# A change to a kernel

A Trainium2 kernel in Tile for eight cores. Each change is traced through the code before it is run; then its result is given, and at the end why.

## The inputs

From the reference program:

~~~python
kernel_name = 'mk_pixart_seq_d1_seqx_r4_4d4d7d'
~~~

The reference program's inputs, by name, type and shape, before any split over the cores:

~~~text
x: bfloat16 [4, 1024, 256]
cond_1024: bfloat16 [4, 256]
ctx_768: bfloat16 [4, 77, 192]
L0_xcond_ln1_w: bfloat16 [256]
L0_xcond_ln1_b: bfloat16 [256]
L0_xcond_g1_w: bfloat16 [256, 256]
L0_xcond_g1_b: bfloat16 [256]
L0_xcond_b1_w: bfloat16 [256, 256]
L0_xcond_b1_b: bfloat16 [256]
L0_xcond_ln2_w: bfloat16 [256]
L0_xcond_ln2_b: bfloat16 [256]
L0_xcond_g2_w: bfloat16 [256, 256]
L0_xcond_g2_b: bfloat16 [256]
L0_xcond_b2_w: bfloat16 [256, 256]
L0_xcond_b2_b: bfloat16 [256]
L0_xcond_sa_wq: bfloat16 [256, 1024]
L0_xcond_sa_wkv: bfloat16 [256, 2048]
L0_xcond_sa_wo: bfloat16 [1024, 256]
L0_xcond_sa_bo: bfloat16 [256]
L0_xcond_ca_lnc_w: bfloat16 [192]
L0_xcond_ca_lnc_b: bfloat16 [192]
L0_xcond_ca_wq: bfloat16 [256, 1024]
L0_xcond_ca_wkv: bfloat16 [192, 2048]
L0_xcond_ca_wo: bfloat16 [1024, 256]
L0_xcond_ca_bo: bfloat16 [256]
L0_xcond_ff_w1: bfloat16 [256, 1024]
L0_xcond_ff_b1: bfloat16 [1024]
L0_xcond_ff_w2: bfloat16 [1024, 256]
L0_xcond_ff_b2: bfloat16 [256]
~~~

## The kernel

This version passes the check below. Parts that the changes do not touch are left out, as marked.

~~~python
import contextlib
import ml_dtypes
import numpy as np
import concourse.bass as bass
import concourse.tile as tile
from concourse import mybir
from concourse.replica_groups import get_cc_xor_peer_info
F32 = mybir.dt.float32
BF = mybir.dt.bfloat16
FH = mybir.dt.float16
AF = mybir.ActivationFunctionType
ALU = mybir.AluOpType
# ... lines 13 to 15 left out
MC = 77
GROUPS = [list(range(8))]
# ... lines 18 to 31 left out
def _tok_order(t):
    return np.ascontiguousarray(t.reshape(32, 2, 128, 4).transpose(0, 1, 3, 2).reshape(32, 1024))
class Step:
    def __init__(self, fn, pe, posts, deps, acc, S, group, last, late):
        self.late = late
        self.fn, self.pe, self.posts, self.deps = fn, pe, posts, deps
        self.acc, self.S, self.group, self.last = acc, S, group, last
        self.done = False
        self.pe_end = self.ready = 0.0
class Order:
# ... lines 42 to 49 left out
        self.units, self.fill = [], []
        self.log = []
    def add(self, fn, pe=0.0, posts=(), deps=(), acc=0, S=0, group=None, last=True, unit=False, late=False):
        st = Step(fn, pe, [p if isinstance(p, list) else [(p,)] for p in posts], list(deps), acc, S, group, last, late)
        (self.units if unit else self.fill).append(st)
        return st
    def start(self, st):
        t = self.t
        for d in st.deps:
            d, after_pe = d if isinstance(d, tuple) else (d, False)
            if not d.done:
                return None
            t = max(t, (d.pe_end if after_pe else d.ready) + self.HOP)
        for objs, k in ((self.accs, st.acc), (self.Ss, st.S)):
            n = self.n_acc if objs is self.accs else 3
            for o in objs[len(objs) - n:len(objs) - n + k]:
                if o[0] is None:
                    return None
                t = max(t, o[0] + 0.06)
        if st.posts and not st.S:
            t = max(t, min(self.free[alt[0][0]] for alt in st.posts[0]) - 1.2 - st.pe)
        return t
    def emit(self, st, t):
        if st.pe and self.idle and t - self.t > 0.3:
            self.idle(int((t - self.t - 0.1) / 0.14))
        end = t + st.pe
        if st.pe:
            self.t = end
        new = []
        for objs, k in ((self.accs, st.acc), (self.Ss, st.S)):
            for _ in range(k):
                objs.append([None])
                new.append(objs[-1])
        if st.group is not None:
            st.group.extend(new)
            new = st.group if st.last else []
        if not st.posts and st.last:
            for o in new:
                o[0] = end
        picks = []
        at = end + self.HOP
        for i, alts in enumerate(st.posts):
            best = None
            for alt in alts:
                x = at
                for j, (e, c) in enumerate(alt):
                    x = max(x, self.free[e]) + c + self.HOP
                y = x + (2.0 if len(alts) > 1 and self.units and any(e == "A" for e, _ in alt) else 0.0)
                if best is None or y < best[0]:
                    best = (y, alt)
            alt = best[1]
            picks.append(alts.index(alt))
            for j, (e, c) in enumerate(alt):
                at = max(at, self.free[e]) + c
                self.free[e] = at
                if len(new) == len(st.posts) > 1:
                    if j == 0:
                        new[i][0] = at
                elif i == 0 and j == 0:
                    for o in new:
                        o[0] = at
                at += self.HOP
        st.pe_end, st.ready, st.done = end, at, True
        self.log.append((t, end, at))
        st.fn(*[p for p, a in zip(picks, st.posts) if len(a) > 1])
    def run_units(self):
        while self.units or any(st.group and not st.last for st in self.fill):
# ... lines 117 to 120 left out
    def step(self, ok):
# ... lines 122 to 126 left out
        for st in self.fill:
# ... lines 128 to 130 left out
            if best is None or t < best[0] - 0.05:
                best = (t, st)
            if t <= self.t + 0.02:
                break
        if self.units:
            t = self.start(self.units[0])
            if t is not None and (best is None or t <= best[0]):
                return self.emit(self.units.pop(0), t)
        assert best is not None, "no step can start"
        self.fill.remove(best[1])
        self.emit(best[1], best[0])
class Chunk:
    def __init__(self, name, t0, n):
        self.name, self.t0, self.n = name, t0, n
        self.nt = n // 128
        self.per = 512 // n
def kernel(tc, ins, outs):
    nc = tc.nc
    out = outs[0]
    pid = nc.sync.partition_id()
    h = pid % 2
    own0 = h * 512
    par0 = (1 - h) * 512
# ... lines 154 to 161 stand in the diff
    idb_d = nc.inline_tensor(np.eye(128).astype(ml_dtypes.bfloat16), name="ident_b")
    def G(n):
        return ins[P_ + n]
    with contextlib.ExitStack() as st:
        sb = st.enter_context(tc.tile_pool(name="sb", bufs=1))
        wk = st.enter_context(tc.tile_pool(name="wk", bufs=2))
        banks = contextlib.ExitStack()
        ps = banks.enter_context(tc.tile_pool(name="ps", bufs=3, space=PSUM))
        pa = banks.enter_context(tc.tile_pool(name="pa", bufs=2, space=PSUM))
        xt = sb.tile([128, 8, 256], BF, name="xt")
        x3 = ins["x"][0]
        sm = sb.tile([32, 128], BF, name="sm")
        nc.vector.memset(sm[:], 0.0)
        eps = sb.tile([128, 1], F32, name="eps")
# ... lines 176 to 183 stand in the diff
        def ld_row(eng, t, r, k, src, w=128):
            eng.dma_start(t[r:r + k, 0:w], src.rearrange("(a b) -> a b", b=w))
        nc.sync.dma_start(xt[:, 0:4, :], x3[bass.ds(par0, 512), :].rearrange("(p j) d -> p j d", j=4))
        identh = sb.tile([128, 128], FH, name="identh")
        identb = sb.tile([128, 128], BF, name="identb")
        nc.scalar.dma_start(identb[:], idb_d[:, :])
        ld_row(nc.scalar, sm, 0, 2, ins["cond_1024"][0])
        ld_row(nc.scalar, sm, 2, 2, G("ln1_w"))
        ld_row(nc.gpsimd, sm, 4, 2, G("ln1_b"))
        ld_row(nc.gpsimd, sm, 6, 2, G("g1_b"))
        ld_row(nc.scalar, sm, 8, 2, G("b1_b"))
        nc.gpsimd.dma_start(identh[:], idf_d[:, :])
        ld(nc.sync, gw["g1_w"][:], G("g1_w"))
        ld(nc.sync, gw["b1_w"][:], G("b1_w"))
        nc.scalar.preload_act_table_set("natural_log_exp_and_others")
        nc.sync.dma_start(xt[:, 4:8, :], x3[bass.ds(own0, 512), :].rearrange("(p j) d -> p j d", j=4))
        wkv = sb.tile([128, 2, 2, 512], BF, name="wkv")
        nc.sync.dma_start(wkv[:, 0, :, :], G("sa_wkv")[:, bass.ds(own0, 512)].rearrange("(k p) m -> p k m", p=128))
        wq = sb.tile([128, 2, 512], BF, name="wq")
        ld(nc.sync, wq[:], G("sa_wq"))
        tab = sb.tile([128, 2, 1024], FH, name="tab", tag="tab")
        td = tab_d[:, :].rearrange("(t p) n -> p t n", p=128)
# ... lines 206 to 213 stand in the diff
        nc.sync.dma_start(ckt[:], ck_d[:, :].rearrange("p (t n) -> p t n", t=2))
        cwkv = sb.tile([128, 4096], BF, name="cwkv", tag="cwkv")[0:96, :].rearrange("p (k m) -> p k m", k=2)
        ld(nc.sync, cwkv, G("ca_wkv"))
        wo = sb.tile([128, 4, 256], BF, name="wo")
        ld(nc.sync, wo[:], G("sa_wo"))
        ld(nc.sync, gw["g2_w"][:], G("g2_w"))
        ld(nc.sync, gw["b2_w"][:], G("b2_w"))
        cwq = sb.tile([128, 2, 1024], BF, name="cwq")
        ld(nc.sync, cwq[:], G("ca_wq"))
        cwo = sb.tile([128, 8, 256], BF, name="cwo")
        ld(nc.sync, cwo[:], G("ca_wo"))
        w1 = sb.tile([128, 2, 1024], BF, name="w1")
        ld(nc.sync, w1[:], G("ff_w1"))
        w2 = sb.tile([128, 8, 256], BF, name="w2")
        ld(nc.sync, w2[:], G("ff_w2"))
        for n, r, k in (("ln2_w", 0, 2), ("ln2_b", 2, 2), ("g2_b", 4, 2), ("b2_b", 6, 2), ("ff_b1", 8, 8)):
# ... lines 230 to 238 stand in the diff
        nc.gpsimd.memset(V2[:, :, 64:65], 1.0)
        pools = {"acc": pa}
        def acc(name="acc"):
            return pools["acc"].tile([128, 512], F32, name=name, tag="acc")
        def acc16(dt, name="acch"):
            return pools["acc"].tile([128, 1024], dt, name=name, tag="acc")
        def wide(name="S"):
            return ps.tile([128, 2, 512], F32, name=name, tag="S")
        def adaln_params(i, smx, smT, gn, bn, wcol, bcol, gcol):
            pg = acc("pg")
            for mi, n in enumerate((gn, bn)):
                for m in range(2):
# ... lines 251 to 253 left out
            T = sb.tile([128, 4], F32, name=f"T{i}")
            A = sb.tile([128, 2], F32, name=f"A{i}")
            B = sb.tile([128, 2], F32, name=f"B{i}")
            nc.vector.tensor_tensor(T[:], pg[:, 0:4], smT[:, gcol:gcol + 4], ALU.add)
            nc.vector.scalar_tensor_tensor(A[:], T[:, 0:2], 1.0, smT[:, wcol:wcol + 2], ALU.add, ALU.mult)
            nc.vector.scalar_tensor_tensor(B[:], T[:, 0:2], 1.0, smT[:, bcol:bcol + 2], ALU.add, ALU.mult)
            nc.vector.tensor_tensor(B[:], B[:], T[:, 2:4], ALU.add)
            return A, B
# ... lines 262 to 267 left out
        def ln_stats(stat_srcs, np_=128, defer=False):
# ... lines 269 to 271 left out
            rs = wk.tile([128, 4], F32, name="rs", bufs=4)
# ... lines 273 to 276 left out
        def ln_rs(n, mv, rs, np_=128):
# ... lines 278 to 280 left out
        def ln_z(tiles, mv, rs, np_=128):
# ... lines 282 to 287 left out
        def ln_T(z, n, yT, AB, n0, act=(0, 1)):
            A, B = AB
# ... lines 290 to 300 left out
        def mm2(dst, w, c, yt, n0, n):
            for k in range(2):
                nc.tensor.matmul(dst, w[:, k, c], yt[:, k, n0:n0 + n], start=(k == 0), stop=(k == 1))
# ... lines 304 to 308 left out
        yT = sb.tile([128, 2, 1024], FH, name="yT", tag="yT")
# ... lines 310 to 313 left out
        last_rope = []
        def rope_steps(w, col0, n0, n, dst, deps, fast=False):
            box = []
            deps = list(deps) + last_rope[-2:-1]
# ... lines 318 to 343 left out
        def k_steps(g, c, deps, fast=False):
            return rope_steps(wkv[:, 0], g * 256, c * 512, 512, lambda: KT[g][:, :, c * 512:(c + 1) * 512], deps, fast)
        def q_steps(g, ck, deps):
            def dst():
                QT[g, ck.name] = sb.tile([128, 2, ck.n], FH, name=f"QT{g}{ck.name}")
                return QT[g, ck.name]
            return rope_steps(wq, g * 256, ck.t0 * 128, ck.n, dst, deps)
        def v_proj(t):
            p = acc("pV")
            for k in range(2):
                nc.tensor.matmul(p[:], yT[:, k, t * 128:(t + 1) * 128], wkv[:, 1, k, :], start=(k == 0), stop=(k == 1))
            nc.vector.tensor_copy(V[:, t, :, 0:64], p[:].rearrange("p (h d) -> p h d", d=64))
        R1 = sb.tile([128, 8, 8], F32, name="R1")
        R2 = sb.tile([128, 4, 16], F32, name="R2")
        class Unit:
            def __init__(self, ck, g, kts, Pt):
                self.ck, self.g, self.kts, self.Pt = ck, g, kts, Pt
            def __call__(self):
                n = self.ck.n
                S = [wide() for _ in range(2)]
# ... lines 364 to 370 left out
                for a in range(2):
                    pt_ = wk.tile([128, 2, 512], BF, name="P", tag=f"P{a}", bufs=PBUFS[a])
# ... lines 373 to 375 left out
        def pv_norm(p, slots_q, slots_h, Obv, rv):
            ns = slots_q * slots_h
            v = p[:, 0:ns * 65].rearrange("p (q h e) -> p q h e", q=slots_q, h=slots_h)
            nc.vector.reciprocal(rv, v[:, :, :, 64])
            nc.vector.tensor_tensor(Obv, v[:, :, :, 0:64], rv.unsqueeze(3).broadcast_to([128, slots_q, slots_h, 64]), ALU.mult)
        def pv_atom(ck, g, Pt, i0, sl, box):
            Ob = OB[ck.name]
# ... lines 383 to 385 left out
            qt, i = sl // ck.per, i0 + sl % ck.per
            for kt in range(8):
                pt_, ki = Pt[kt, i // 2]
                c0 = ki * ck.n + qt * 128
                nc.tensor.matmul(p[:, sl * 65:sl * 65 + 65], pt_[:, i % 2, c0:c0 + 128],
                                 V[:, kt, g * 4 + i, :], start=(kt == 0), stop=(kt == 7))
            if sl == 3:
                hh = g * 4 + i0
                pv_norm(p, ck.nt, ck.per, Ob[:, :, hh * 64:(hh + ck.per) * 64].rearrange("p q (h d) -> p q h d", d=64),
                        R1[:, ck.t0:ck.t0 + ck.nt, hh:hh + ck.per])
        def pv_steps(ck, g, Pt, deps):
            out_ = []
            for i0 in range(0, 4, ck.per):
                box, group, prev = [], [], []
                for sl in range(4):
                    L_ = sl == 3
                    st_ = O.add(lambda i0=i0, sl=sl, box=box: pv_atom(ck, g, Pt, i0, sl, box), .3,
                                [("D", .6)] if L_ else [], list(deps) + prev, acc=1 if sl == 0 else 0, group=group, last=L_)
                    prev = [(st_, True)]
                    out_.append(st_)
            return out_
        def copy(o, i_, act):
            if act:
                nc.scalar.copy(o, i_)
            else:
                nc.vector.tensor_copy(o, i_)
        def o_T(Ob, OT, qt, nm, act=False):
            p = acc16(BF, "OTp")
# ... lines 414 to 428 stand in the diff
        OWN = [Chunk("a", 4, 256), Chunk("b", 6, 256)]
        OB = {c.name: sb.tile([128, c.nt, 512], BF, name=f"Ob{c.name}", tag=f"ob_{c.name}") for c in [C0] + OWN}
        OT = {c.name: sb.tile([128, 4, c.n], BF, name=f"OT{c.name}", tag=f"ot_{c.name}") for c in [C0] + OWN}
# ... lines 432 to 442 stand in the diff
            cst.append(ln_stats([ctx[:]], MC, defer=True))
        def ctx_rs():
            cst.append(ln_rs(1, *cst[0], MC))
        def ctx_T():
            zc = ln_z([ctx[:]], *cst[1], MC)
            pc = acc16(FH, "pc")
            for m in range(2):
                nc.tensor.transpose(pc[:96, m * 128:m * 128 + MC], zc[:MC, 0, m * 96:(m + 1) * 96], identh[:MC, :MC])
            for m in range(2):
                nc.vector.tensor_scalar(cT[:, m, :], pc[:96, m * 128:m * 128 + MC], smT2[:96, 16 + m:17 + m],
                                        smT2[:96, 18 + m:19 + m], ALU.mult, ALU.add)
        def ctx_k(g):
            p = acc("pK2")
            pv_ = p[:, 0:2 * MC].rearrange("p (e n) -> p e n", e=2)
            for e in range(2):
                mm2(pv_[:, e, :], cwkv, slice(g * 256 + e, g * 256 + 256, 2), cT, 0, MC)
            mc, ms = rope_tiles()
            for m_, ti in ((mc, 0), (ms, 1)):
# ... lines 461 to 470 stand in the diff
                nc.tensor.matmul(p[:MC, :], cT[:, k, :], cwkv[:, k, 1024 + g * 512:1024 + (g + 1) * 512],
                                 start=(k == 0), stop=(k == 1))
            nc.vector.tensor_copy(V2[:, g * 8:(g + 1) * 8, 0:64], p[:MC, :].rearrange("p (h d) -> p h d", d=64))
        POOL = [mybir.EngineType.Pool]
        def peer_send(cc, sem, dst, src, arm, rank_xor):
            pi = get_cc_xor_peer_info(arm.logical, rank_xor)
            cc.remote_dma(dst, src, remote_sem=sem, pid=pi.peer_pid, routing_id=pi.peer_routing_id,
                          dma_engine_mask=pi.peer_dma_mask)
        def arrivals(arm, rank_xor):
            return bin(get_cc_xor_peer_info(arm.logical ^ rank_xor, rank_xor).peer_dma_mask).count("1")
        def send_partial():
            flat = [t[:].rearrange("p a b -> p (a b)") for t in (recv, part)]
            with tc.collective(replica_groups=GROUPS, shared_outs=[flat[0]], sems=1) as cc:
                for arm in tc.SwitchCoreId(POOL, n=128):
                    peer_send(cc, cc.sems[0], *flat, arm, 1)
                    cc.wait_inc(cc.sems[0], arrivals(arm, 1), acquire=[flat[0]])
        EV = {}
        def ev_alloc(t0, tag, size):
            t = sb.tile([128, size], BF, name=f"every{t0}", tag=tag)[:, 0:4096].rearrange("p (t r f) -> p t r f", t=2, r=8)
            nc.gpsimd.memset(t[:, :, 1:8, :], 0.0)
            for i in range(2):
                EV[t0 + i] = t[:, i]
        def out_piece(cc, t):
            ev, sem = EV[t], cc.sems[t]
            for arm in tc.SwitchCoreId(POOL, n=128):
                r = arm.logical % 8
                if r:
                    peer_send(cc, sem, ev[:, r, :], ev[:, 0, :], arm, r)
                else:
                    cc.wait_entry_barrier(synchronizes=[])
                    cc.wait_inc(sem, sum(arrivals(arm, x) for x in range(1, 8)), acquire=[ev[:, 1:8, :]])
            nc.sync.dma_start(out.rearrange("b (r p j) d -> p (b r) j d", r=2, j=4)[:, :, t, :], ev)
        X1, X2, Y2, Y3, HT = {}, {}, {}, {}, {}
# ... lines 504 to 585 stand in the diff
            pd = wide("pd")
            def spin(n, w=256):
                for _ in range(n):
                    nc.tensor.matmul(pd[:, 0, 0:w], xt[:, 0, 0:128], xt[:, 0, 0:w], start=True, stop=True)
            def stats(t, j0, n):
                for j in range(j0, j0 + n):
                    nc.vector.bn_stats(t[0][:, j, :], xt[:, t[3] + j, :])
                    nc.vector.bn_aggr(t[1][:, j, :], t[0][:, j, :])
            def stat_tiles(c):
                return (wk.tile([128, 4, 6], F32, name="stt"), wk.tile([128, 4, 2], F32, name="mv", bufs=4),
                        wk.tile([128, 4], F32, name="rs", bufs=4), c)
# ... lines 597 to 599 left out
            condT = sb.tile([128, 2], BF, name="condT")
# ... lines 601 to 603 left out
            spin(4)
            AB1 = adaln_params(1, sm, smT, "g1_w", "b1_w", 2, 4, 6)
            spin(10)
            z0 = ln_z([xt[:, j, :] for j in range(4)], st0[1], st0[2])
            stats(st1, 0, 1)
            ln_T(z0, 4, yT, AB1, 0)
# ... lines 610 to 621 left out
            qs = wk.tile([128, 2, 512], FH, name="qs", tag="qs")
            ks = wk.tile([128, 2, 512], FH, name="ks", tag="qs")
            for e in range(2):
                nc.scalar.copy(qs[:, e, :], pQ[e])
            def products(ms_, src, sl, n):
                for m_, ti in zip(ms_, (0, 1)):
                    nc.vector.tensor_tensor(m_[:, :, 0:n], src, tab[:, ti, sl].unsqueeze(1).broadcast_to([128, 2, n]), ALU.mult)
            mk = rope_tiles()
            products(mk, pK0v, slice(0, 128), 128)
            rope_add(KT[0][:, :, 0:128], *mk, slice(0, 128), (nc.vector, nc.vector))
            for e in range(2):
                pKr = acc("pKr")
                mm2(pKr[:, 0:384], wk_, slice(e, 256, 2), yT, 128, 384)
                nc.scalar.copy(ks[:, e, 0:384], pKr[:, 0:384])
            spin(8)
            mq = rope_tiles()
            for e in range(2):
                stats(st1, 2 + e, 1)
                for m_, ti in zip(mq, (0, 1)):
                    nc.vector.tensor_tensor(m_[:, e, :], qs[:, e, :], tab[:, ti, 0:512], ALU.mult)
            ln_rs(4, st1[1], st1[2])
            rope_add(QT[0, "p"], *mq, slice(0, 512), (nc.vector, nc.vector))
            z1 = ln_z([xt[:, 4 + j, :] for j in range(4)], st1[1], st1[2])
            mk = rope_tiles()
            products(mk, ks[:, :, 0:384], slice(128, 512), 384)
# ... lines 647 to 653 stand in the diff
                        bx["stt"] = wk.tile([128, 4, 6], F32, name="stt")
                        bx["mv"] = wk.tile([128, 4, 2], F32, name="mv", bufs=4)
                        bx["rs"] = wk.tile([128, 4], F32, name="rs", bufs=4)
                    nc.vector.bn_stats(bx["stt"][:, j, :], srcs(j))
                    nc.vector.bn_aggr(bx["mv"][:, j, :], bx["stt"][:, j, :])
                def rs():
                    ln_rs(n, bx["mv"], bx["rs"])
                def zz():
                    bx["z"] = ln_z([srcs(j) for j in range(n)], bx["mv"], bx["rs"])
                def tt(a0, a1):
                    ln_T(bx["z"], n, dstf(), AB(), n0, (a0, a1))
                ss, prev = [], []
# ... lines 666 to 684 stand in the diff
            allu = []
            def sa_chunk(ck, g):
                PT[ck.name, g] = {}
                us = []
                for k0 in range(0, 8, ck.per):
                    kts = list(range(k0, k0 + ck.per))
                    dd = kdep[g, k0 // 4] + qdep[g, ck.name]
                    n = len(allu)
                    for a in range(2):
                        if n >= PBUFS[a]:
                            old = allu[n - PBUFS[a]]
                            dd = dd + [(x, True) for x in old.pv if x.half == a]
                    u = O.add(Unit(ck, g, kts, PT[ck.name, g]), .64, [("A", .905), ("A", .905)], dd, S=2, unit=True)
                    u.pv = []
                    allu.append(u)
                    us.append(u)
                pvs = pv_steps(ck, g, PT[ck.name, g], us + vv)
                for n, x in enumerate(pvs):
                    x.half = (n // 4) * ck.per // 2
                for u in us:
                    u.pv = pvs
                PV[ck.name, g] = pvs
                return us
            lasts = {}
            FLEX_T = [[(("D", .35),), (("A", .5),)]]
            FLEX_W = [[(("D", .35),), (("A", .5),)]]
            sa_chunk(C0, 0)
            qdep[0, "a"] = [q_steps(0, A, [y1])]
            qdep[1, "a"] = [q_steps(1, A, [y1])]
            sa_chunk(C0, 1)
            smT2 = sb.tile([128, 32], F32, name="smT2")
            AB2 = []
            def small2():
# ... lines 718 to 723 stand in the diff
            c2 = O.add(ctx_rs, 0, [("A", .45)], [c1])
            c3 = O.add(ctx_T, .15, [("D", 1.0)], [c2, m2], acc=1)
            ck_ = []
            for g in range(4):
# ... lines 728 to 776 stand in the diff
            pd2 = st.enter_context(tc.tile_pool(name="pd", bufs=1, space=PSUM, reuse_waits="tile"))
            pd = pd2.tile([128, 2, 256], F32, name="pd2")
# ... lines 779 to 795 stand in the diff
~~~

## The check

Each version is built for the chip and then run in the instruction-level simulator with its race detector on. The run must end, and the outputs must be finite and agree with the reference within bounds. A version can fail by a data race, a semaphore race, a deadlock, NaN or inf, wrong values, a read of memory that it has not written, or a refusal by the build. The simulator fills memory that was never written with NaN and refuses most reads of bytes that still belong to an earlier tile. Tile gives a tile its slot at its first write; tiles of one tag take their slots in the order in which the code first writes them, while other ready work may be reordered; a deadlock over slots is found when the kernel is built. The race detector takes semaphore waits and drains, with what follows from them, as order. Queue order serves between TensorE's matmuls and transposes, except in the row-tile case below; on another engine it does not order a compute instruction's write after an earlier compute instruction's read, whatever the distance. It also counts as data races, when nothing orders them, two engines on one PSUM bank and 32-partition quadrant, reads included; two matmuls from different row tiles of one tiling mode into one bank and quadrant; and two Pool instructions in which different Q7 cores both read or both write the same 16 partitions, the cores being counted from each operand's start partition. A wait on an engine's compute instruction covers its earlier compute instructions. Most reads of SBUF or PSUM bytes last written under another tensor's name are refused, padding included.

## Change 1, to the kernel above

~~~diff
--- before.py
+++ after.py
@@ -154,8 +154,6 @@
     sin_np, cos_np = _tables()
     tab_np = np.concatenate([np.tile(_tok_order(cos_np), (4, 1)), np.tile(_tok_order(sin_np), (4, 1))], 0)
     tab_d = nc.inline_tensor(tab_np.astype(np.float16), name="rope_tab")
-    t4_np = np.concatenate([np.tile(_tok_order(cos_np), (2, 1)), np.tile(_tok_order(sin_np), (2, 1))], 0)
-    tab4_d = nc.inline_tensor(t4_np.astype(np.float16), name="rope_tab4")
     ck = np.concatenate([np.tile(cos_np[:, :MC], (4, 1)), np.tile(sin_np[:, :MC], (4, 1))], 1)
     ck_d = nc.inline_tensor(ck.astype(np.float32), name="rope_ctx")
     idf_d = nc.inline_tensor(np.eye(128).astype(np.float16), name="ident_h")
@@ -176,8 +174,6 @@
         nc.vector.memset(eps[:], 1e-5)
         sm2 = sb.tile([32, 128], BF, name="sm2")
         nc.vector.memset(sm2[:], 0.0)
-        ones1 = sb.tile([1, 128], BF, name="ones1")
-        nc.vector.memset(ones1[:], 1.0)
         gw = {n: sb.tile([128, 2, 256], BF, name=n) for n in ("g1_w", "b1_w", "g2_w", "b2_w")}
         def ld(eng, t, src):
             eng.dma_start(t, src.rearrange("(k p) m -> p k m", p=src.shape[0] // t.shape[1]))
@@ -206,8 +202,6 @@
         nc.sync.dma_start(tab[:, :, 0:512], td[:, :, bass.ds(par0, 512)])
         nc.sync.dma_start(tab[:, :, 512:1024], td[:, :, bass.ds(own0, 512)])
         nc.sync.dma_start(wkv[:, 1, :, :], G("sa_wkv")[:, bass.ds(own0 + 1024, 512)].rearrange("(k p) m -> p k m", p=128))
-        tab4 = sb.tile([128, 512], FH, name="tab4")
-        nc.sync.dma_start(tab4[:], tab4_d[:, bass.ds(own0, 512)])
         ctx = sb.tile([MC, 192], BF, name="ctx")
         nc.sync.dma_start(ctx[:], ins["ctx_768"][0])
         ckt = sb.tile([128, 2, MC], F32, name="ckt")
@@ -230,9 +224,9 @@
             ld_row(nc.sync, sm2, r, k, G(n))
         ld_row(nc.sync, sm2, 16, 2, G("ca_lnc_w"), 96)
         ld_row(nc.sync, sm2, 18, 2, G("ca_lnc_b"), 96)
-        bo = sb.tile([1, 3, 256], BF, name="bo")
+        bo = sb.tile([128, 3, 256], BF, name="bo")
         for i, n in enumerate(("sa_bo", "ca_bo", "ff_b2")):
-            nc.sync.dma_start(bo[:, i, :], G(n).rearrange("(a b) -> a b", a=1))
+            nc.sync.dma_start(bo[:, i, :], G(n).rearrange("(a b) -> a b", a=1).broadcast_to([128, 256]))
         V = sb.tile([128, 4160], BF, name="V", tag="V")[:].rearrange("p (t h d) -> p t h d", t=8, h=8)
         nc.gpsimd.memset(V[:, :, :, 64:65], 1.0)
         V2 = sb.tile([MC, 16, 65], BF, name="V2")
@@ -414,15 +408,10 @@
             for m in range(nm):
                 nc.tensor.transpose(p[:, m * 128:(m + 1) * 128], Ob[:, qt, m * 128:(m + 1) * 128], identb[:])
             copy(OT[:, :, qt * 128:(qt + 1) * 128], p[:, 0:nm * 128].rearrange("p (m t) -> p m t", m=nm), act)
-        def out_proj(OTs, nm, w, bias_i, qt, extra):
+        def out_proj(OTs, nm, w, qt):
             p = acc("pW")
             for m in range(nm):
-                nc.tensor.matmul(p[:, 0:256], OTs[:, m, qt * 128:(qt + 1) * 128], w[:, m, :], start=(m == 0),
-                                 stop=(bias_i is None and m == nm - 1))
-            if bias_i is not None:
-                for e in extra:
-                    nc.tensor.matmul(p[:, 0:256], identb[:], e, start=False, stop=False)
-                nc.tensor.matmul(p[:, 0:256], ones1[:], bo[:, bias_i, :], start=False, stop=True)
+                nc.tensor.matmul(p[:, 0:256], OTs[:, m, qt * 128:(qt + 1) * 128], w[:, m, :], start=(m == 0), stop=(m == nm - 1))
             return p
         shift = SHIFT
         C0 = Chunk("p", 0, 512)
@@ -432,11 +421,8 @@
         part = sb.tile([128, 4, 256], BF, name="part")
         recv = sb.tile([128, 4, 256], BF, name="recv")
         K2 = sb.tile([128, 4, 3, MC], FH, name="K2")
-        KS = sb.tile([128, 16, MC], FH, name="KS")
-        cwr = sb.tile([128, 2, 16, 128], BF, name="cwr")
-        def rep_wq(k, r):
-            nc.gpsimd.tensor_copy(cwr[:, k].rearrange("p h (r e i) -> p r h e i", r=2, e=2)[:, r],
-                                  cwq[:, k, :].rearrange("p (h i e) -> p h e i", i=32, e=2))
+        xr = sb.tile([128, 4, 256], F32, name="xr", tag="res")
+        x1b = sb.tile([128, 4, 256], F32, name="x1_bias")
         cT = sb.tile([96, 2, MC], FH, name="cT")
         cst = []
         def ctx_stats():
@@ -461,10 +447,6 @@
                 nc.vector.tensor_tensor(m_[:, :, :MC], pv_, ckt[:, ti, :].unsqueeze(1).broadcast_to([128, 2, MC]), ALU.mult)
             rope_add(K2[:, g, 0:2, :], mc, ms, slice(0, MC), (nc.gpsimd, nc.gpsimd))
             nc.gpsimd.tensor_scalar(K2[:, g, 2, :], K2[:, g, 0, :], -1.0, 0.0, ALU.mult, ALU.add)
-        def ctx_stack():
-            for b, which in enumerate((0, 1, 1, 2)):
-                for i in range(4):
-                    nc.sync.dma_start(KS[b * 32:(b + 1) * 32, i:16:4, :], K2[i * 32:(i + 1) * 32, :, which, :])
         def ctx_v(g):
             p = acc("pV2")
             for k in range(2):
@@ -504,82 +486,91 @@
         class CA:
             def __init__(self, ck):
                 self.ck, self.q4, self.P, self.Ob = ck, {}, {}, None
-            def proj(self, j, act):
-                ck = self.ck
-                t0 = (ck.t0 - 4) * 128
+            def proj(self, g, act):
+                n0 = self.ck.t0 * 128
                 p = acc("pQ")
-                for hs in range(2):
-                    for k in range(2):
-                        nc.tensor.matmul(p[:, hs * 256:(hs + 1) * 256], cwr[:, k, 2 * j + hs, :], Y2[ck.name][:, k, :],
-                                         start=(k == 0), stop=(k == 1))
-                q4 = wk.tile([128, 2, 256], FH, name="q4", bufs=8)
-                tb = tab4[:, t0:t0 + 256].unsqueeze(1).broadcast_to([128, 2, 256])
-                pv = p[:].rearrange("p (h n) -> p h n", h=2)
+                pv = p[:].rearrange("p (e n) -> p e n", e=2)
+                for e in range(2):
+                    mm2(pv[:, e, :], cwq, slice(g * 256 + e, g * 256 + 256, 2), Y2[self.ck.name], 0, 256)
+                q4 = wk.tile([128, 2, 2, 256], FH, name="q4", bufs=4)
+                tb = tab[:, :, n0:n0 + 256].unsqueeze(2).broadcast_to([128, 2, 2, 256])
                 if act:
                     qs = wk.tile([128, 2, 512], FH, name="qs2", tag="qs")[:, :, 0:256]
                     nc.scalar.copy(qs, pv)
-                    nc.gpsimd.tensor_tensor(q4[:], qs, tb, ALU.mult)
+                    nc.gpsimd.tensor_tensor(q4[:], qs.unsqueeze(1).broadcast_to([128, 2, 2, 256]), tb, ALU.mult)
                 else:
-                    nc.vector.tensor_tensor(q4[:], pv, tb, ALU.mult)
-                self.q4[j] = q4
-            def unit(self, j):
-                S = acc("S2")
-                for hs in (1, 0):
-                    nc.tensor.matmul(S[:MC, hs * 256:hs * 256 + 256], KS[:, 2 * j + hs, :], self.q4[j][:, hs, :], start=True, stop=True)
-                pt_ = wk.tile([128, 512], BF, name="PC", tag="PC", bufs=8)
-                nc.scalar.activation(pt_[:MC], S[:MC], AF.Exp, scale=0.125)
-                self.P[j] = pt_
-            def pv(self, j):
+                    nc.vector.tensor_tensor(q4[:], pv.unsqueeze(1).broadcast_to([128, 2, 2, 256]), tb, ALU.mult)
+                self.q4[g] = q4
+            def unit(self, u):
+                S = [acc("S2") for _ in range(4)]
+                for gi in range(2):
+                    g = 2 * u + gi
+                    q4 = self.q4[g]
+                    for pi, (k_, cs, e) in enumerate(((0, 0, 0), (1, 0, 1), (1, 1, 0), (2, 1, 1))):
+                        for i in range(4):
+                            r = slice(32 * i, 32 * i + 32)
+                            nc.tensor.matmul(S[i][:MC, gi * 256:gi * 256 + 256], K2[r, g, k_, :], q4[r, cs, e, :],
+                                             start=(pi == 0), stop=(pi == 3))
+                for i in range(4):
+                    pt_ = wk.tile([128, 512], BF, name="PC", tag="PC", bufs=8)
+                    nc.scalar.activation(pt_[:MC], S[i][:MC], AF.Exp, scale=0.125)
+                    self.P[u, i] = pt_
+            def pv(self, u, i):
                 p = acc("pO2")
                 for qt in range(2):
-                    for hs in range(2):
-                        sl = qt * 2 + hs
-                        c0 = hs * 256 + qt * 128
-                        nc.tensor.matmul(p[:, sl * 65:sl * 65 + 65], self.P[j][:MC, c0:c0 + 128],
-                                         V2[:, 2 * j + hs, :], start=True, stop=True)
-                hh = 2 * j
+                    for gi in range(2):
+                        sl = qt * 2 + gi
+                        c0 = gi * 256 + qt * 128
+                        nc.tensor.matmul(p[:, sl * 65:sl * 65 + 65], self.P[u, i][:MC, c0:c0 + 128],
+                                         V2[:, 8 * u + 4 * gi + i, :], start=True, stop=True)
                 t0 = self.ck.t0 - 4
                 if self.Ob is None:
                     self.Ob = sb.tile([128, self.ck.nt, 1024], BF, name=f"Ob2{self.ck.name}", tag={"a": "KT0", "b": "KT1"}[self.ck.name])
-                pv_norm(p, 2, 2, self.Ob[:, :, hh * 64:(hh + 2) * 64].rearrange("p q (h d) -> p q h d", d=64),
-                        R2[:, t0:t0 + 2, hh:hh + 2])
+                hh = slice(8 * u + i, 8 * u + i + 5, 4)
+                pv_norm(p, 2, 2, self.Ob[:].rearrange("p q (h d) -> p q h d", d=64)[:, :, hh, :], R2[:, t0:t0 + 2, hh])
             def outT(self, qt, act):
                 if qt == 0:
-                    self.OT = sb.tile([128, 8, self.ck.n], BF, name=f"OT2{self.ck.name}", tag={"a": "tab", "b": "yT"}[self.ck.name])
+                    self.OT = sb.tile([128, 8, self.ck.n], BF, name=f"OT2{self.ck.name}")
                 o_T(self.Ob, self.OT, qt, 8, act)
-            def outW(self, qt, act):
+            def outW(self, qt):
                 ck = self.ck
                 if qt == 0:
                     X2[ck.name] = sb.tile([128, ck.nt, 256], BF, name=f"x2{ck.name}")
-                p = out_proj(self.OT, 8, cwo, 1, qt, [X1[ck.name][:, qt, :]])
-                copy(X2[ck.name][:, qt, :], p[:, 0:256], act)
+                p = out_proj(self.OT, 8, cwo, qt)
+                nc.vector.tensor_tensor(X2[ck.name][:, qt, :], p[:, 0:256], x1b[:, ck.t0 - 4 + qt, :], ALU.add)
         def saT(ck, qt, act):
             o_T(OB[ck.name], OT[ck.name], qt, 4, act)
-        def saW(ck, qt, act):
+        def saW(ck, qt):
             if qt == 0:
                 X1[ck.name] = sb.tile([128, ck.nt, 256], BF, name=f"x1{ck.name}")
-            p = out_proj(OT[ck.name], 4, wo, 0, qt, [xt[:, ck.t0 + qt, :], recv[:, ck.t0 - 4 + qt, :]])
-            copy(X1[ck.name][:, qt, :], p[:, 0:256], act)
-        def ffn1(hT, y3):
-            for m in range(8):
-                p = acc("pH")
-                mm2(p[:], w1, slice(m * 128, (m + 1) * 128), y3, 0, 512)
-                nc.scalar.activation(hT[m // 4][:, m % 4, :], p[:], AF.Gelu, bias=smT2[:, 8 + m:9 + m])
-        def ffn2(hT, ck, qt):
+            p = out_proj(OT[ck.name], 4, wo, qt)
+            nc.vector.tensor_tensor(X1[ck.name][:, qt, :], p[:, 0:256], xr[:, ck.t0 - 4 + qt, :], ALU.add)
+        def plus_bias(dst, src, i):
+            nc.gpsimd.tensor_tensor(dst, src, bo[:, i, :].unsqueeze(1).broadcast_to(list(src.shape)), ALU.add)
+        hT = {}
+        def ffn1(ck, m0):
+            if m0 == 0:
+                hT[ck.name] = sb.tile([128, 8, 256], BF, name=f"hT{ck.name}", tag={"a": "ob_p", "b": "ot_p"}[ck.name])
+            p = acc("pH")
+            for i in range(2):
+                mm2(p[:, i * 256:i * 256 + 256], w1, slice((m0 + i) * 128, (m0 + i + 1) * 128), Y3[ck.name], 0, 256)
+            for i in range(2):
+                m = m0 + i
+                nc.scalar.activation(hT[ck.name][:, m, :], p[:, i * 256:i * 256 + 256], AF.Gelu, bias=smT2[:, 8 + m:9 + m])
+        def ffn2(ck, qt):
             t = ck.t0 - 4 + qt
             p = acc("pF")
             for m in range(8):
-                nc.tensor.matmul(p[:, 0:256], hT[m // 4][:, m % 4, t * 128:(t + 1) * 128], w2[:, m, :], start=(m == 0), stop=False)
-            nc.tensor.matmul(p[:, 0:256], identb[:], X2[ck.name][:, qt, :], start=False, stop=False)
-            nc.tensor.matmul(p[:, 0:256], ones1[:], bo[:, 2, :], start=False, stop=True)
-            copy(EV[t][:, 0, :], p[:, 0:256], t % 2)
+                nc.tensor.matmul(p[:, 0:256], hT[ck.name][:, m, qt * 128:(qt + 1) * 128], w2[:, m, :], start=(m == 0), stop=(m == 7))
+            nc.vector.tensor_tensor(EV[t][:, 0, :], p[:, 0:256], x2b[0][:, t, :], ALU.add)
+        x2b = []
         A, B = OWN
         O = Order()
         PBUFS = (11, 14)
         def part_T(qt, act=0):
             o_T(OB["p"], OT["p"], qt, 4, act)
         def part_W(qt, act=0):
-            p = out_proj(OT["p"], 4, wo, None, qt, [])
+            p = out_proj(OT["p"], 4, wo, qt)
             copy(part[:, qt, :], p[:, 0:256], act)
         ALL = {mybir.EngineType.PE, mybir.EngineType.Activation, mybir.EngineType.DVE, mybir.EngineType.Pool}
         with tc.manual_schedule(engines=ALL):
@@ -647,7 +638,7 @@
             rope_add(KT[0][:, :, 128:512], *mk, slice(0, 384), (nc.vector, nc.vector))
             O.free["D"] = 2.5
             boxes = {}
-            def norm_chain(key, srcs, n, dstf, AB, n0, deps):
+            def norm_chain(key, srcs, n, dstf, AB, n0, deps, table=()):
                 bx = {}
                 def stat(j):
                     if j == 0:
@@ -666,19 +657,20 @@
                 for j in range(n):
                     x = O.add(lambda j=j: stat(j), 0, [("D", .55)], [deps[j]] + prev if deps else prev)
                     prev = [(x, True)] if j < n - 1 else [x]
-                a = O.add(rs, 0, [("A", .45)], prev)
+                a = O.add(rs, 0, [("A", .45)], prev + list(table))
+                bx["rs_step"] = a
                 b = O.add(zz, 0, [("D", .26 * n)], [a])
                 c1, c2 = (.45, .66) if n == 4 else (.32, .48)
-                return O.add(tt, .06 * 2 * n, [[(("D", c1),), (("A", c2),)]] * 2, [b], acc=2)
+                return O.add(tt, .06 * 2 * n, [[(("D", c1),), (("A", c2),)]] * 2, [b], acc=2), a
             z1r = O.add(lambda: None, 0, [("D", .01)])
             y1 = O.add(lambda a0, a1: ln_T(z1, 4, yT, AB1, 512, (a0, a1)), .5, [[(("D", .45),), (("A", .66),)]] * 2, [z1r], acc=2)
             k01 = k_steps(0, 1, [y1], fast=True)
             k10 = k_steps(1, 0, [(k01, True)])
             q1p = q_steps(1, C0, [(k01, True)])
-            vv = [O.add(lambda t=t: v_proj(t), .54, [("D", .6)], [(k01, True)], acc=1) for t in range(4)]
+            vv = [O.add(lambda t=t: v_proj(t), .54, [("D", .6)], [k01], acc=1) for t in range(4)]
             k11 = k_steps(1, 1, [y1])
             vv += [O.add(lambda t=t: v_proj(t), .54, [("D", .6)], [y1], acc=1) for t in range(4, 8)]
-            rq = [O.add(lambda k=k, r=r: rep_wq(k, r), 0, [("G", 1.0)], [k11]) for k in range(2) for r in range(2)]
+            xb = O.add(lambda: plus_bias(xr[:], xt[:, 4:8, :], 0), 0, [("G", 2.3)], [k11])
             PT, U, PV = {}, {}, {}
             kdep = {(0, 0): [], (0, 1): [k01], (1, 0): [k10], (1, 1): [k11]}
             qdep = {(0, "p"): [], (1, "p"): [q1p]}
@@ -718,6 +710,17 @@
                 p2 = acc16(BF)
                 nc.tensor.transpose(p2[:, 0:32], sm2[:, :], identb[0:32, 0:32])
                 nc.vector.tensor_copy(smT2[:], p2[:, 0:32])
+            pT = [O.add(lambda a, qt=qt: part_T(qt, a), .3, FLEX_T, PV["p", 0] + PV["p", 1], acc=1) for qt in range(4)]
+            pW = [O.add(lambda a, qt=qt: part_W(qt, a), .55, FLEX_W, [pT[qt]], acc=1) for qt in range(4)]
+            snd = O.add(send_partial, 0, [("G", 1.0)], pW)
+            got = O.add(lambda: None, 0, [("G", .01)], [snd])
+            qdep[0, "b"] = [q_steps(0, B, [y1])]
+            qdep[1, "b"] = [q_steps(1, B, [y1])]
+            for h_ in range(2):
+                O.add(lambda h_=h_: nc.gpsimd.tensor_tensor(xr[:, 2 * h_:2 * h_ + 2, :], xr[:, 2 * h_:2 * h_ + 2, :],
+                                                            recv[:, 2 * h_:2 * h_ + 2, :], ALU.add), 0, [("G", 1.2)], [got, xb])
+            xrs = O.fill[-2:]
+            sa_chunk(A, 0)
             m2 = O.add(small2, .1, [("D", .1)], [k11], acc=1)
             ab2 = O.add(lambda: AB2.append(adaln_params(2, sm2, smT2, "g2_w", "b2_w", 0, 2, 4)), .5, [("D", .5)], [m2], acc=1)
             c1 = O.add(ctx_stats, 0, [("D", .5)], [k11])
@@ -728,49 +731,84 @@
                 x = O.add(lambda g=g: ctx_k(g), .3, [("D", .5), ("G", .85)], [c3] + last_rope[-2:-1], acc=1)
                 last_rope.append(x)
                 ck_.append(x)
-            cs = O.add(ctx_stack, 0, [("G", .01)], ck_)
             cv = [O.add(lambda g=g: ctx_v(g), .54, [("D", .6)], [c3], acc=1) for g in range(2)]
-            qdep[0, "b"] = [q_steps(0, B, [y1])]
-            qdep[1, "b"] = [q_steps(1, B, [y1])]
-            pT = [O.add(lambda a, qt=qt: part_T(qt, a), .3, FLEX_T, PV["p", 0] + PV["p", 1], acc=1) for qt in range(4)]
-            pW = [O.add(lambda a, qt=qt: part_W(qt, a), .55, FLEX_W, [pT[qt]], acc=1) for qt in range(4)]
-            snd = O.add(send_partial, 0, [("G", 1.0)], pW)
-            got = O.add(lambda: None, 0, [("G", .01)], [snd])
-            sa_chunk(A, 0)
             sa_chunk(A, 1)
             sa_chunk(B, 0)
             sa_chunk(B, 1)
             caA, caB = CA(A), CA(B)
             def sa_out(ck):
                 T = [O.add(lambda a, qt=qt: saT(ck, qt, a), .3, FLEX_T, PV[ck.name, 0] + PV[ck.name, 1], acc=1) for qt in range(2)]
-                return [O.add(lambda a, qt=qt: saW(ck, qt, a), .95, FLEX_W, [T[qt], got], acc=1) for qt in range(2)]
+                W = [O.add(lambda qt=qt: saW(ck, qt), .55, [("D", .4)], [T[qt], xrs[OWN.index(ck)]], acc=1) for qt in range(2)]
+                t0 = ck.t0 - 4
+                O.add(lambda: plus_bias(x1b[:, t0:t0 + 2, :], X1[ck.name][:], 1), 0, [("G", 1.2)], W)
+                return W, O.fill[-1]
             def y2_of(ck, w):
                 def dst():
                     Y2[ck.name] = sb.tile([128, 2, ck.n], FH, name=f"y2{ck.name}")
                     return Y2[ck.name]
                 return norm_chain("y2", lambda j: X1[ck.name][:, j, :], 2, dst, lambda: AB1, 0, w)
-            def ca_steps(ca_, y2, prev):
+            def ca_steps(ca_, y2, xb_, prev):
                 ck = ca_.ck
                 pj, un, pvl = [], [], []
-                for j in range(8):
-                    dd = [y2] + rq + ([(prev["un"][j], True)] if prev else [])
-                    pj.append(O.add(lambda a, j=j: ca_.proj(j, a), .55, [[(("D", .62),), (("A", .57), ("G", 1.15))]], dd, acc=1))
-                    dd = [cs, pj[j]] + ([(prev["pv"][j], True)] if prev else [])
-                    un.append(O.add(lambda j=j: ca_.unit(j), .28, [("A", .57)], dd, acc=1, late=True))
-                    pvl.append(O.add(lambda j=j: ca_.pv(j), .2, [("D", .6)], [un[j]] + cv + [(x, True) for x in allu], acc=1, late=True))
-                T = [O.add(lambda a, qt=qt: ca_.outT(qt, a), .5, [[(("D", .6),), (("A", .9),)]], pvl + [(x, True) for x in guardT[ck.name]], acc=1) for qt in range(2)]
-                W = [O.add(lambda a, qt=qt: ca_.outW(qt, a), 1.35, FLEX_W, [T[qt]], acc=1) for qt in range(2)]
+                for u in range(2):
+                    for g in (2 * u, 2 * u + 1):
+                        dd = [y2] + ([(prev["un"][u], True)] if prev else [])
+                        pj.append(O.add(lambda a, g=g: ca_.proj(g, a), .55, [[(("D", 1.2),), (("A", .5), ("G", 2.3))]], dd, acc=1))
+                    dd = ck_ + pj[-2:] + ([(x, True) for x in prev["pv"][4 * u:4 * u + 4]] if prev else [])
+                    un.append(O.add(lambda u=u: ca_.unit(u), 1.2, [("A", .5)] * 4, dd, acc=4, late=True))
+                    for i in range(4):
+                        pvl.append(O.add(lambda u=u, i=i: ca_.pv(u, i), .14, [("D", .6)],
+                                         [un[u]] + cv + [(x, True) for x in allu], acc=1, late=True))
+                T = [O.add(lambda a, qt=qt: ca_.outT(qt, a), .5, [[(("D", .6),), (("A", .9),)]], pvl, acc=1) for qt in range(2)]
+                W = [O.add(lambda qt=qt: ca_.outW(qt), 1.1, [("D", .4)], [T[qt], xb_], acc=1) for qt in range(2)]
                 return {"un": un, "pv": pvl, "W": W}
-            guardT = {"a": last_rope, "b": last_rope + vv}
-            wA = sa_out(A)
-            yA = y2_of(A, wA)
-            wB = sa_out(B)
-            yB = y2_of(B, wB)
-            dA = ca_steps(caA, yA, None)
-            dB = ca_steps(caB, yB, dA)
-            y3 = sb.tile([128, 2, 512], FH, name="y3")
-            norm_chain("y3", lambda j: X2["a"][:, j, :], 2, lambda: y3, lambda: AB2[0], 0, dA["W"])
-            norm_chain("y3", lambda j: X2["b"][:, j, :], 2, lambda: y3, lambda: AB2[0], 256, dB["W"])
+            def y3_of(ck, w, table=()):
+                def dst():
+                    Y3[ck.name] = sb.tile([128, 2, 256], FH, name=f"y3{ck.name}")
+                    return Y3[ck.name]
+                return norm_chain("y3", lambda j: X2[ck.name][:, j, :], 2, dst, lambda: AB2[0], 0, w, table)
+            def table(name, deps):
+                return O.add(lambda: nc.scalar.preload_act_table_set(name), 0, [("A", 1.3)], deps)
+            def x2b_step(ck, w):
+                t0 = ck.t0 - 4
+                def f():
+                    if not x2b:
+                        x2b.append(sb.tile([128, 4, 256], F32, name="x2_bias", tag="res"))
+                    plus_bias(x2b[0][:, t0:t0 + 2, :], X2[ck.name][:], 2)
+                return O.add(f, 0, [("G", 1.2)], w + [(x, True) for x in saws])
+            def ffn_steps(ck, y3, tb, xb_, more=()):
+                f1 = [O.add(lambda m=m: ffn1(ck, m), .55, [("A", .62)], [y3, tb], acc=1) for m in range(0, 8, 2)]
+                f2 = []
+                for qt in range(2):
+                    f2.append(O.add(lambda qt=qt: ffn2(ck, qt), 1.1, [("D", .4)], f1 + [xb_], acc=1))
+                    O.add(lambda t=ck.t0 - 4 + qt: out_piece(cc[0], t), 0, [("G", 1.5)], [f2[-1], opened])
+                return f1, f2
+            cc = []
+            ev0 = O.add(lambda: ev_alloc(0, "cwkv", 4096), 0, [("G", 3.5)], ck_ + cv)
+            wA, xA = sa_out(A)
+            yA, _ = y2_of(A, wA)
+            wB, xB = sa_out(B)
+            saws = wA + wB
+            ev1 = O.add(lambda: ev_alloc(2, "V", 4160), 0, [("G", 3.5)], PV["b", 1])
+            opened = O.add(lambda: cc.append(st.enter_context(tc.collective(
+                replica_groups=GROUPS, shared_outs=[EV[t][:, 1:8, :] for t in range(4)], sems=4, stream="gather"))),
+                0, [("G", .5)], [ev0, ev1])
+            yB, _ = y2_of(B, wB)
+            dA = ca_steps(caA, yA, xA, None)
+            x2A = x2b_step(A, dA["W"])
+            y3A, rsA = y3_of(A, dA["W"])
+            dB = ca_steps(caB, yB, xB, dA)
+            tb1 = table("gelu_and_others", [(x, True) for x in dB["un"]] + [(rsA, True)])
+            fA, gA = ffn_steps(A, y3A, tb1, x2A)
+            tb2 = table("natural_log_exp_and_others", [(x, True) for x in fA])
+            x2B = x2b_step(B, dB["W"])
+            y3B, rsB = y3_of(B, dB["W"], [tb2])
+            tb3 = table("gelu_and_others", [(rsB, True)])
+            ffn_steps(B, y3B, tb3, x2B)
+            O.emit(O.units.pop(0), 0.0)
+            for x in (z1r, y1):
+                O.fill.remove(x)
+                O.emit(x, O.start(x))
             O.run_units()
             banks.close()
             pools["acc"] = st.enter_context(tc.tile_pool(name="pt", bufs=7, space=PSUM, reuse_waits="tile"))
@@ -779,17 +817,4 @@
             O.n_acc = 7
             O.accs = [[O.t + 1.0] for _ in range(7)]
             O.idle = spin
-            evs = [O.add(lambda: ev_alloc(0, "cwkv", 4096), 0, [("G", 3.5)], ck_ + cv),
-                   O.add(lambda: ev_alloc(2, "V", 4160), 0, [("G", 3.5)], PV["b", 1])]
             O.run_rest()
-            nc.scalar.preload_act_table_set("gelu_and_others")
-            cc = st.enter_context(tc.collective(replica_groups=GROUPS, shared_outs=[EV[t][:, 1:8, :] for t in range(4)], sems=4,
-                                                stream="gather"))
-            hT = [sb.tile([128, 4, 512], BF, name=f"hT{i}", tag=t) for i, t in enumerate(("ob_p", "ot_p"))]
-            spin(8)
-            ffn1(hT, y3)
-            spin(4)
-            for i, ck in enumerate(OWN):
-                for qt in range(2):
-                    ffn2(hT, ck, qt)
-                    out_piece(cc, 2 * i + qt)
~~~

### Trace

1. Hunks in order.
 - `t4_np`/`tab4_d`, `ones1`, `tab4` go.
 - `bo` becomes [128,3,256], loaded by a broadcast DMA.
 - `out_proj` loses its bias and identity matmuls.
 - `KS`, `cwr`, `rep_wq`, `ctx_stack` go; `xr` (tag "res") and `x1b`, both F32, arrive.
 - `CA` is rewritten per group: `q4` [128,2,2,256] with 4 bufs, four S banks per unit, 32-row matmuls, strided heads in `pv`, `OT2` without a tag.
 - `saW`, `outW`, `ffn2` add an SBUF tensor on VectorE; `ffn1` goes per chunk; `hT` takes tags "ob_p"/"ot_p".
 - `norm_chain` returns a pair and takes `table`.
 - The partial exchange and `sa_chunk(A, 0)` move ahead of `small2`; recv is added into `xr` on Pool.
 - `y3` splits per chunk; table loads, `x2b`, the gather collective and the output pieces become steps; three steps are emitted by hand before `run_units`.

2. Removed names. `rq`, `cs`, `guardT`, `tab4`, `KS`, `cwr` and `ones1` have no use in the printed new lines. `guardT` protected reuse of "tab" and "yT" by `OT2`. `OT2` no longer takes those tags, so `tab` stays alive for `proj`, and the guard's absence removes no needed order.

3. `bo`. The source is [1,256] broadcast to 128 partitions; the Trainium skill on DMA allows a source to repeat. All 128 partitions of each of three columns are written before `plus_bias` reads them.

4. Is the residual sum preserved? Formerly x1 = W + xt + recv + sa_bo. Now `xr` = xt[:,4:8] + bo0, then += recv in halves 0:2 and 2:4, then `saW` adds `xr[:, ck.t0 - 4 + qt]`: A uses 0,1 and B uses 2,3, guarded by `xrs[0]` and `xrs[1]`. `x1b` = X1 + bo1 feeds `outW`; `x2b` = X2 + bo2 feeds `ffn2`. Each term appears once.

5. recv. The add is created with deps `[got, xb]`, so it is emitted after `send_partial`, whose `wait_inc(..., acquire=[flat[0]])` covers recv under its own name. Pool reads SBUF only here, legal. The wait holds up Pool, but the peer's send rests on its own `pW`, so no cycle arises.

6. `proj` layout. For g=0, e=0 the weight columns are 0,2,...,254, giving 128 outputs: partition 32i+r is head i, pair r. `tab` repeats 32 rows four times, which matches. Columns `n0` = 512 for A and 768 for B fall in the own half. Both e groups lie in one bank, columns 0:256 and 256:512, run one after the other, so the second start clears bits only after the first is complete. The multiply has three free dims, like `pv_norm`'s, with one PSUM operand on VectorE; the Pool branch reads the SBUF copy.

7. `unit` arithmetic. The terms are (k0, cos, e0), (k1, cos, e1), (k1, sin, e0), (k2, sin, e1), with k2 = -k0. Their sum is k0(qe c - qo s) + k1(qo c + qe s): a rotated product. All four pairs are right.

8. Do row tiles collide in PSUM? i = 0..3 starts at partition 0, 32, 64, 96, so four row tiles run together. The Trainium skill on PSUM says different row tiles must not share a bank and quadrant. Each `S[i]` is a separate [128,512] F32 tile, exactly 2048 bytes, one bank; only tile i writes it. Within the bank gi=0 runs pi 0..3 before gi=1 begins, so no open group loses its bits. Reuse of the bank for another i follows the activation that reads it.

9. Are four acc banks available? `pa` has 2, the late pool 7. `unit` is `late=True`; the lines of `run_units` and `step` that use the flag are left out, but the old `unit` and `pv` carried it too. With 7 banks plus `pd2` (2048 bytes) the total is 8. Four S tiles fit.

10. `pv`. u=1, i=3: heads 8+3=11 and 15, `hh = slice(11, 16, 4)` gives 11, 15; V2 index 8u+4gi+i gives 11, 15. Last column 3*65+65 = 260, inside 512. All `Ob2` heads for u=0,1 and i=0..3 are covered: 16.

11. Slots. `q4`: A takes 4; B's proj for u waits for A's `un[u]` to be emitted, so the oldest slots are free. "PC": A takes 8; B's unit u needs A's pv 4u..4u+3. The readers precede the new writers in each case.

12. Tag reuse. "res": `x2b` first written after all of `saws`, the last readers of `xr`. "ob_p"/"ot_p": 8*256*2 = 4096 bytes, equal to the old occupants, whose readers are the partial steps that precede `got`. "KT0"/"KT1": pv deps hold all of `allu`. "cwkv": `ev0` follows `ck_ + cv`.

13. "V": `ev1` depends on `PV["b", 1]` only. Could a `PV["b", 0]` or A step be emitted later and leave a cycle? Those steps stand earlier in `fill`, depend on earlier units, and compete for the same acc slots with ties going to the earlier entry. The printed scheduler therefore takes them first, though part of the selection is left out. No concrete reversal follows from the printed lines.

14. Opening the gather early. `opened` needs `ev0` and `ev1`, so the memsets of `EV[t][:,1:8]` precede readiness. `out_piece` needs `opened` and its `ffn2`. Rank 0 waits on Pool for seven arrivals of semaphore t; other ranks do not wait for rank 0 beyond its readiness, so they advance. One semaphore serves one piece, and increments do not mix.

15. Activation tables. `tb1` follows all B exps and `rsA`; `tb2` follows A's Gelus; B's rs depends on `tb2`; `tb3` follows `rsB`; B's Gelus follow `tb3`. Copies live in every set by the skill's ScalarE page. No function runs in a wrong set.

16. Hand-emitted steps. The first unit has empty deps; `z1r` has none; `y1` depends on `z1r`, done. `O.start(y1)` must not be None, which holds if both initial acc entries are numbers; that constructor is left out.

17. Space. Removed: 256 + 1024 + 2464 + 8192 = 11936 bytes. Added: `xr` 4096, `x1b` 4096, two `OT2` 8192 = 16384. `q4` is unchanged at 8192 and the two `y3` equal the old one. Growth is about 4.4 KB; rope tiles, z tiles and others are left out, so the total cannot be formed, yet the visible tiles come to about 195 KB, so this remains a real risk.

18. Weighing. No race, wrong index or unwritten read was found. The riskiest new access is the four row tiles accumulating at once, closed by `S = [acc("S2") for _ in range(4)]`. Remaining doubts are SBUF space and the early "V" reuse. The forecast is a pass.

Verdict before the run: it passes the check (chance of passing: 66 in 100).

### Result

The version passed the check.

## Why change 1 passed

A near version deadlocked:

~~~text
concourse.bass_interp.DeadlockException: Deadlock detected!
Tile x1b_2085 (needed by I-2091, InstTensorTensor from kernel.py::547) is waiting for a slot of tag 'x1b' (without tag= or offset=, a tile's tag is its name) of pool 'sb' (bufs=1); all of that tag's slots are held by x1b_189.
If the tiles on a line above must be live at the same time, raise bufs= for their tag or give some of them another tag.
Core 0, ins I-2097, InstTensorTensor from kernel.py::547 deadlocked waiting for instruction I-2091, InstTensorTensor from kernel.py::547 to start in instruction I-2097
[cut]
~~~

From that version to this one:

~~~diff
--- before.py
+++ after.py
@@ -423,5 +423,5 @@
         K2 = sb.tile([128, 4, 3, MC], FH, name="K2")
         xr = sb.tile([128, 4, 256], F32, name="xr", tag="res")
-        x1b = sb.tile([128, 4, 256], F32, name="x1b")
+        x1b = sb.tile([128, 4, 256], F32, name="x1_bias")
         cT = sb.tile([96, 2, MC], FH, name="cT")
         cst = []
@@ -774,5 +774,5 @@
                 def f():
                     if not x2b:
-                        x2b.append(sb.tile([128, 4, 256], F32, name="x2b", tag="res"))
+                        x2b.append(sb.tile([128, 4, 256], F32, name="x2_bias", tag="res"))
                     plus_bias(x2b[0][:, t0:t0 + 2, :], X2[ck.name][:], 2)
                 return O.add(f, 0, [("G", 1.2)], w + [(x, True) for x in saws])
~~~

The place where the near version broke is the tag of a tile that is given none. Tile then takes the tile's name as its tag, and pool `sb` has `bufs=1`; the near version's message states this rule.

`saW` names its tile `name=f"x1{ck.name}"`. For chunk "b" that is "x1b", the name the bias tile had in the near version. The two tiles then shared one slot. The message matches: `x1b_2085`, needed by a TensorTensor, waits for tag 'x1b', held by `x1b_189`. Line 547 of the message, counted from the hunk header `+486`, is the add in `saW`, so `x1b_2085` is `X1["b"]`, first written there, and `x1b_189` is the bias tile, already written by chunk "a"'s `plus_bias`.

The slot could never come free. The bias tile is still to be written by `plus_bias(x1b[:, t0:t0 + 2, :], X1[ck.name][:], 1)` for chunk "b", which reads `X1["b"]`, the tile that waits.

In this version `name="x1_bias"` gives the bias tile its own tag, so both tiles can be live at once. Tile raised the deadlock while building, so nothing would have reached a chip. The pass itself shows nothing about a chip.

The trace in hindsight. No step decided the main risk: step 12 goes through tag reuse but skips tiles whose tag is their name, so the pair "x1b" and `f"x1{ck.name}"` was not tested, though `name="x1_bias"` closes it.

Step 5, "The wait holds up Pool", is false: `cc.wait_inc` holds no engine by default; later accesses to the `acquire=` buffer wait. Step 14, "Rank 0 waits on Pool for seven arrivals", is false in the same way; the count is `sum(arrivals(arm, x) for x in range(1, 8))`, a sum of mask bits over seven peers.

Steps 9, 13, 16 and 17 lean on left-out lines. The result settles the space doubt of step 17 and the "V" order of step 13.

To carry over. When a change adds a tile without `tag=` or `offset=` to a pool with `bufs=1`, compare its name with every name that an f-string in that pool can produce for another tile without `tag=` or `offset=`, since equal names then share one slot and can deadlock if both tiles must be live.
